# A change to a kernel

A Trainium2 kernel in Tile. Each change is traced through the code before it is run; then its result is given, and at the end why.

## The inputs

From the reference program:

~~~python
kernel_name = 'mk_xattn_ffn_d2_seqx_r4_0a30f8'
~~~

The reference program's inputs, by name, type and shape:

~~~text
x: float32 [16, 112, 256]
ctx_1024: float32 [16, 375, 256]
mask_BxS_bk1: bool [16, 112]
L0_xattn_Wq: float32 [256, 1024]
L0_xattn_Wk: float32 [256, 1024]
L0_xattn_Wv: float32 [256, 1024]
L0_xattn_Wo: float32 [1024, 256]
L0_xattn_bo: float32 [256]
L0_ffn_gate_w: float32 [2, 256]
L0_ffn_w1: float32 [2, 256, 1024]
L0_ffn_b1: float32 [2, 1024]
L0_ffn_w2: float32 [2, 1024, 256]
L0_ffn_b2: float32 [2, 256]
L0_ffn_sw1: float32 [256, 1024]
L0_ffn_sb1: float32 [1024]
L0_ffn_sw2: float32 [1024, 256]
L0_ffn_sb2: float32 [256]
L1_ffn_weight_int8: int8 [256, 256]
L1_ffn_weight_scale: float32 [256, 1]
L1_ffn_bias: float32 [256]
~~~

## The kernel

This version passes the check below. Parts that the changes do not touch are left out, as marked.

~~~python
from collections import deque
from contextlib import ExitStack
import concourse.bass as bass
import concourse.tile as tile
from concourse import bass_isa, mybir
from concourse._compat import with_exitstack
from concourse.masks import make_identity
F32 = mybir.dt.float32
I32 = mybir.dt.int32
BF16 = mybir.dt.bfloat16
I8 = mybir.dt.int8
U8 = mybir.dt.uint8
# ... lines 13 to 15 left out
PSUM = bass.MemoryType.PSUM
P = 128
B, S, D = 16, 112, 256
SK = 375
KC, NKC = 125, 3
# ... lines 21 to 23 left out
DC = D // P
MC = INNER // P
FC = HID // P
GB = 2
NG = B // GB
GT = GB * S
# ... lines 30 to 33 left out
ESCALE = D ** -0.5
ROUND = 1.5 * 2.0**23
UN = 4
UD = INNER // UN
UH = H // UN
QB = S // 4
KB = (SK + 31) // 32
KP = (P, P, SK - 2 * P)
WARM = 4
POOL_PLACES = 7
SORTED = ((0, 8, 128), (8, 12, 112))
NSORT = SORTED[-1][1]
@with_exitstack
def tile_kernel(
    ctx: ExitStack,
# ... lines 49 to 54 stand in the diff
    wv,
    wo,
    bo,
    gate_wt,
    w1,
    b1_t,
    w2,
    b2_t,
    b2_rows,
    sb2_row,
    sw1,
    sb1_t,
    sw2,
    sb2_t,
    wi8_t,
    wscale,
    bias,
    out,
):
    nc = tc.nc
    ctx.enter_context(tc.manual_schedule())
    wpool = ctx.enter_context(tc.tile_pool(name="weights", bufs=1))
    const = ctx.enter_context(tc.tile_pool(name="const", bufs=1))
    ctxp = ctx.enter_context(tc.tile_pool(name="ctx", bufs=3))
    tmp = ctx.enter_context(tc.tile_pool(name="tmp", bufs=2))
    small = ctx.enter_context(tc.tile_pool(name="small", bufs=4))
    first_att = ExitStack()
    awpool = first_att.enter_context(tc.tile_pool(name="att_weights", bufs=1))
    act = first_att.enter_context(tc.tile_pool(name="act", bufs=2))
    dram = ctx.enter_context(tc.tile_pool(name="dram", bufs=1, space=bass.MemoryType.DRAM))
    ps_sc = ctx.enter_context(tc.tile_pool(name="ps_sc", bufs=2, space=PSUM))
    ps_gen = ctx.enter_context(tc.tile_pool(name="ps_gen", bufs=4, space=PSUM))
    def gen(name):
# ... lines 88 to 134 stand in the diff
        act.tile([P, GB * P], F32, tag=f"qT{i}", name=f"qT{i}", bufs=1) for i in range(MC)
    ]
    p_places = [
        act.tile([P, KB * 32], F32, tag=f"p{i}", name=f"p{i}", bufs=1) for i in range(2 * UH - 2)
    ]
    for t in qT_places:
        nc.vector.memset(t, 0.0)
    for t in p_places:
        nc.vector.memset(t[:, SK:], 0.0)
    pi = gen("pi")
    for _ in range(WARM):
        nc.tensor.matmul(pi[:, :SK], idle[:, :P], idle, start=True, stop=True)
    ident = const.tile([P, P], F32, tag="ident", name="ident")
# ... lines 148 to 156 stand in the diff
    negb = const.tile([S, B], F32, tag="negb", name="negb")
    wi_sb = const.tile([P, DC, D], BF16, tag="wi", name="wi")
    def late_constants():
        nc.vector.tensor_tensor(b2sum, b2_sb[:, 0, :], b2_sb[:, 1, :], ALU.add)
        nc.vector.tensor_tensor(b2sum, b2sum, sb2_sb, ALU.add)
        nc.vector.tensor_scalar(negb, mask_sb.bitcast(U8), 1.0, NEG_BIG, ALU.subtract, ALU.mult)
        nc.vector.tensor_copy(wi_sb, wi8_sb.bitcast(I8))
        nc.vector.tensor_tensor(b1_more, b1_sb[:, 1, :], b1_sb[:, 0, :], ALU.subtract)
    b1_more = const.tile([P, FC], F32, tag="b1_more", name="b1_more")
    chains = {}
    places = [0]
    def step(key):
        c = chains[key]
        said = c["steps"].popleft()()
        c["from"] = places[0] + (said if isinstance(said, int) else 0)
        if not c["steps"]:
            del chains[key]
    def pump(count):
        for _ in range(count):
            places[0] += 1
            for key, c in chains.items():
                if c["from"] <= places[0]:
                    step(key)
                    break
    def finish(key):
        while key in chains:
            step(key)
    def chain(key, steps):
        chains[key] = {"steps": deque(steps), "from": 0}
    normed = {}
    def norm(bs, name):
        n = len(bs)
        mv = small.tile([S, n, 2], F32, tag=f"mv{n}", name=f"mv_{name}_{bs[0]}")
        v = small.tile([S, n], F32, tag=f"var{n}", name=f"var_{name}_{bs[0]}")
        y = small.tile([S, n], F32, tag=f"rs_y{n}", name=f"y_{name}_{bs[0]}")
        steps = []
        for i, b in enumerate(bs):
            st = small.tile([S, 6], F32, tag="bn", name=f"bn_{name}_{b}")
            steps.append(lambda st=st, b=b: nc.vector.bn_stats(st, xs[b]))
            steps.append(lambda st=st, i=i: nc.vector.bn_aggr(mv[:, i, :], st))
        def root():
            nc.gpsimd.tensor_scalar(v, mv[:, :, 1], EPS_LN, None, ALU.add)
            nc.gpsimd.tensor_tensor(y, v, half[:, :n], ALU.pow)
            return POOL_PLACES
        steps.append(root)
        def rows(b, i):
            if name == "l1":
                xn = tmp.tile([S, D], F32, tag="xn1", name=f"xn_{name}_{b}")
            else:
                xn = tmp.tile([S, D], F32, tag="xn", name=f"xn_{name}_{b}", bufs=4)
            nc.vector.tensor_scalar(
                xn, xs[b], mv[:, i, 0:1], y[:, i : i + 1], ALU.subtract, ALU.mult
            )
            normed[name, b] = xn
        return steps + [lambda b=b, i=i: rows(b, i) for i, b in enumerate(bs)]
    def transposed(dst, src, name):
        pt = gen(f"pt_{name}")
        for c in range(DC):
            nc.tensor.transpose(
# ... lines 216 to 245 stand in the diff
            nc.tensor.matmul(
                pk[:, :SK],
                wk_sb[:, dc, m * P : (m + 1) * P],
                ctxT[b][:, dc, :],
                start=(dc == 0),
                stop=(dc == DC - 1),
            )
        t = act.tile([P, SK], F32, tag="kT", name=f"kT_{b}_{m}", bufs=2)
        if on_act:
            nc.scalar.copy(t, pk[:, :SK])
        else:
            nc.vector.tensor_copy(t, pk[:, :SK])
        kT[b, m] = t
    def make_v(b, k, cs):
        if cs[0] == 0:
            vv[b, k] = act.tile([P, NKC, UD], F32, tag="v", name=f"v_{b}_{k}", bufs=1)
        pv = gen(f"pv_{b}_{k}_{cs[0]}")
        for n, c in enumerate(cs):
            for dc in range(DC):
                nc.tensor.matmul(
                    pv[: KP[c], n * UD : (n + 1) * UD],
                    ctxT[b][:, dc, c * P : c * P + KP[c]],
                    wv_sb[:, dc, k * UD : (k + 1) * UD],
                    start=(dc == 0),
                    stop=(dc == DC - 1),
                )
        n, kp = len(cs), KP[cs[0]]
        to = vv[b, k][:kp, cs[0] : cs[0] + n, :]
        of = pv[:kp, : n * UD].rearrange("p (c n) -> p c n", c=n)
        if cs[0] == 0:
            nc.scalar.copy(to, of)
        else:
            nc.vector.tensor_copy(to, of)
# ... lines 279 to 290 stand in the diff
            xT0[g] = act.tile([P, DC, GT], F32, tag="xT0", name=f"xT0_{g}", bufs=1)
        transposed(
            xT0[g][:, :, i * S : (i + 1) * S], normed["l0", g * GB + i], f"x0_{g}_{i}"
        )
    def make_q(g, m):
        pq = gen(f"pq_{g}_{m}")
        for dc in range(DC):
            nc.tensor.matmul(
                pq[:, :GT],
                wq_sb[:, dc, m * P : (m + 1) * P],
                xT0[g][:, dc, :],
                start=(dc == 0),
                stop=(dc == DC - 1),
            )
        t = qT_places[(g * MC + m) % len(qT_places)]
        to = t.rearrange("p (a q) -> p a q", q=32)[:, :, :QB]
        of = pq[:, :GT].rearrange("p (a q) -> p a q", q=QB)
# ... lines 308 to 311 left out
        qT[g, m] = t
    probs, pTs, oT = {}, {}, {}
    soft = {}
    def scores(u):
        b, k = divmod(u, UN)
        g, i = divmod(b, GB)
        for j2 in range(2):
            m = 2 * k + j2
            sc = ps_sc.tile([P, 2, 512], F32, tag="sc", name=f"sc_{b}_{m}")
            for j in range(2):
                r = slice(j * DH, (j + 1) * DH)
                nc.tensor.matmul(
                    sc[:, j, :SK],
                    qT[g, m][r, i * P : (i + 1) * P],
                    kT[b, m][r, :],
# ... lines 327 to 329 left out
            nmax = small.tile([P, 2], F32, tag="nmax", name=f"nmax_{b}_{m}")
            nc.vector.tensor_reduce(nmax, sc[:, :, :SK], AX.X, ALU.max, negate=True)
            soft[u, j2] = (sc, nmax)
        probs[u] = []
    def exps(u, j2):
        sc, nmax = soft.pop((u, j2))
        den = small.tile([P, 2], F32, tag="den", name=f"den_{u}_{j2}")
        for j in range(2):
            p = p_places[(u * UH + 2 * j2 + j) % len(p_places)]
            nc.scalar.activation(
                p[:, :SK], sc[:, j, :SK], AF.Exp, bias=nmax[:, j : j + 1], accum_out=den[:, j : j + 1]
            )
            probs[u].append(p)
        soft[u, j2] = den
    def divide(u, j2):
        den = soft.pop((u, j2))
        rden = small.tile([P, 2], F32, tag="rden", name=f"rden_{u}_{j2}")
        nc.vector.reciprocal(rden, den)
        for j in range(2):
            p = probs[u][2 * j2 + j][:, :SK]
            nc.gpsimd.tensor_scalar(p, p, rden[:, j : j + 1], None, ALU.mult)
    def probs_T(p, name, on_act, pool, tag, bufs):
        pt = gen(f"pp_{name}")
        for c in range(NKC):
            nc.tensor.transpose(
                pt[:KC, c * S : (c + 1) * S], p[:, c * KC : (c + 1) * KC], ident[:S, :S]
            )
        t = pool.tile([KC, NKC * S], F32, tag=tag, name=f"pT_{name}", bufs=bufs)
        if on_act:
            nc.scalar.copy(t, pt[:KC, : NKC * S])
        else:
            nc.vector.tensor_copy(t, pt[:KC, : NKC * S])
# ... lines 362 to 370 left out
    def unit_move(u):
        pT = act.tile([P, NKC, 4, UH * 32], F32, tag="pT", name=f"pT_{u}")
        of = blocked.pop(u).rearrange("p (c m) q -> p c m q", m=4)
# ... lines 374 to 381 left out
    def unit_stay(pT, of):
        for i in range(4):
            r = slice(i * 32, (i + 1) * 32)
            nc.scalar.copy(pT[r, :, i, :], of[r, :, i, :])
    def weighted(u):
        b, k = divmod(u, UN)
        if k == 0:
            oT[b] = act.tile([P, MC, S], F32, tag="oT", name=f"oT_{b}", bufs=1)
        pa = gen(f"pa_{b}_{k}")
        pT = pTs.pop(u)
        for j2 in range(2):
            for c in range(NKC):
                for j in range(2):
                    h = 2 * j2 + j
                    nc.tensor.matmul(
# ... lines 397 to 399 left out
                        vv[b, k][: KP[c], c, h * DH : (h + 1) * DH],
                        pT[: KP[c], c, :, h * 32 : h * 32 + QB],
                        start=(c == 0),
                        stop=(c == NKC - 1),
# ... lines 404 to 408 left out
    ffn_in, masked, fin = {}, {}, []
    def attention_out(b):
        po = gen(f"po_{b}")
        for m in range(MC):
            nc.tensor.matmul(
                po[:S, :D], oT[b][:, m, :], big["wo"][:, m, :], start=(m == 0), stop=(m == MC - 1)
            )
        nc.vector.tensor_tensor(xs[b], po[:S, :D], xs[b], ALU.add)
        chain(("l1", b), norm([b], "l1"))
    def ffn_turn(b):
        g, i = divmod(b, GB)
        if i == 0:
            last = g == NG - 1
            pool = fin[0] if last else tmp
            ffn_in[g] = [
                pool.tile([P, DC, GT], F32, tag=f"ffn_x{k}", name=f"ffn_x{k}_{g}", bufs=1)
                for k in range(1 if b < NSORT else 2)
# ... lines 426 to 428 left out
    def gate_scores(b):
        g, i = divmod(b, GB)
        sl = slice(i * S, (i + 1) * S)
        pg = gen(f"pg_{b}")
        for dc in range(DC):
            nc.tensor.matmul(
                pg[:S, :2],
                ffn_in[g][0][:, dc, sl],
# ... lines 437 to 443 left out
    def gate(b):
        gs = gate_scores(b)
        to = small.tile([S, 1], F32, tag="second", name=f"second_{b}")
        nc.vector.tensor_tensor(to, gs[:, 1:2], gs[:, 0:1], ALU.is_gt)
        m1 = tmp.tile([P, D], F32, tag="row", name=f"m1_{b}", bufs=4)[:S]
        nc.gpsimd.tensor_scalar(m1, normed["l1", b], to, None, ALU.mult)
        masked[b] = m1
    def ffn_turn_masked(b):
        g, i = divmod(b, GB)
        transposed(ffn_in[g][1][:, :, i * S : (i + 1) * S], masked[b], f"m1_{b}")
    def sort_gate(b):
        s = sort_of[b]
        gs = gate_scores(b)
        nc.vector.tensor_tensor(second[:, b : b + 1], gs[:, 1:2], gs[:, 0:1], ALU.is_gt)
        if b == s.first:
            nc.vector.tensor_copy(seconds[:, b : b + 1], second[:, b : b + 1])
        else:
            nc.vector.tensor_tensor(
                seconds[:, b : b + 1], seconds[:, b - 1 : b], second[:, b : b + 1], ALU.add
            )
    def sort_place(b):
        s = sort_of[b]
        i = b - s.first
        pr = gen(f"pr_{b}")
        nc.tensor.matmul(
            pr[:S, 0:1], before, second[:, b : b + 1], start=True, stop=(i == 0)
        )
        if i:
            nc.tensor.matmul(
                pr[:S, 0:1], ones[:S, :S], seconds[:, b - 1 : b], start=False, stop=True
            )
        n = small.tile([S, 1], F32, tag="number", name=f"number_{b}")
        nc.vector.scalar_tensor_tensor(
            n, s.mirror[:, i : i + 1], second[:, b : b + 1], s.number[:, i : i + 1], ALU.mult, ALU.add
        )
        nc.vector.tensor_tensor(place[:, b : b + 1], n, pr[:S, 0:1], ALU.subtract)
    def sort_put(b):
        nc.gpsimd.indirect_dma_start(
            sort_of[b].x,
            bass.IndirectOffsetOnAxis(ap=place[:, b : b + 1], axis=0),
# ... lines 484 to 486 left out
    def sort_counts(s):
        pn = gen(f"pn_{s.first}")
        b = s.last - 1
        nc.tensor.matmul(pn[:, 0:1], ones[:S, :], seconds[:, b : b + 1], start=True, stop=True)
        n = small.tile([P, 1], F32, tag="count", name=f"count_{s.first}")
        nc.vector.tensor_copy(n, pn[:, 0:1])
        nc.vector.tensor_scalar(s.which, s.bound, n, None, ALU.is_le)
        nc.vector.tensor_copy(s.index, s.which[0:1, :])
    crow = const.tile([S, 2, D], F32, tag="crow", name="crow")
    def constant_rows():
        rb = small.tile([P, 2, FC], F32, tag="rb", name="rb", bufs=1)
        nc.vector.tensor_scalar(rb, b1_sb, 0.0, None, ALU.max)
        acc = [tmp.tile([P, D], F32, tag="row", name=f"crow{e}", bufs=4) for e in range(2)]
        steps = []
        for f in range(FC):
            for e in range(2):
                w = expert_w[e][1][:, f, :]
                if f == 0:
                    steps.append(
# ... lines 506 to 509 left out
                else:
                    steps.append(
                        lambda e=e, w=w, f=f: nc.vector.scalar_tensor_tensor(
                            acc[e], w, rb[:, e, f : f + 1], acc[e], ALU.mult, ALU.add
                        )
                    )
        steps.append(lambda: nc.vector.tensor_tensor(acc[0], acc[0], acc[1], ALU.subtract))
        steps.append(lambda: nc.vector.tensor_tensor(acc[1][:3], acc[1][:3], b2r_sb, ALU.add))
        constant_rows_acc.append(acc)
        chain("crow", steps)
    constant_rows_acc = []
    def constant_rows_end():
        finish("crow")
        acc = constant_rows_acc.pop()
        pr = gen("pr_c")
        for j, e in enumerate((1, 0)):
            nc.tensor.matmul(
                pr[:S, j * D : (j + 1) * D], ones[:, :S], acc[e], start=True, stop=True
            )
        nc.vector.tensor_copy(crow, pr[:S, : 2 * D].rearrange("p (j d) -> p j d", j=2))
    expert_w = {}
    def load_expert(key, e, part, dma=nc.sync):
        if part == 0:
            t = wpool.tile([P, DC, HID], F32, tag="ew1", name=f"ew1_{key}", bufs=2)
            expert_w[key] = [t, None]
            src = w1
        else:
            t = wpool.tile([P, FC, D], F32, tag="ew2", name=f"ew2_{key}", bufs=2)
# ... lines 538 to 546 stand in the diff
        if part == 0:
            slot_e[s, i] = nc.sync.value_load(s.index[0:1, i : i + 1], min_val=0, max_val=1)
        load_expert((s.first, i), slot_e[s, i], part)
    def slot_rows(s, i):
        t = tmp.tile([P, D], F32, tag="row", name=f"row_{s.first}_{i}", bufs=4)
        nc.sync.dma_start(out=t[: s.slot], in_=s.x[i * s.slot : (i + 1) * s.slot, :])
        slot_of[s, i] = t
    def slot_turn(s, i):
        t = slot_of.pop((s, i))
        n = s.slot
        pt = gen(f"pt_s{s.first}_{i}")
        for c in range(DC):
            nc.tensor.transpose(
                pt[:, c * n : (c + 1) * n], t[:n, c * P : (c + 1) * P], ident[:n, :n]
            )
        xT = tmp.tile([P, DC, P], F32, tag="slot_x", name=f"slot_x{s.first}_{i}", bufs=1)
        nc.scalar.copy(xT[:, :, :n], pt[:, : DC * n].rearrange("p (c s) -> p c s", c=DC))
        b1 = small.tile([P, FC], F32, tag="slot_b1", name=f"slot_b1_{s.first}_{i}", bufs=2)
        nc.vector.scalar_tensor_tensor(
            b1, b1_more, s.which[:, i : i + 1], b1_sb[:, 0, :], ALU.mult, ALU.add
        )
        slot_of[s, i] = (xT, b1)
    class Rows:
        def __init__(self, name, src, parts, wa, ba, wb):
            self.name, self.src, self.parts, self.wa, self.ba, self.wb = name, src, parts, wa, ba, wb
            self.n = src[0].shape[-1] if isinstance(src, list) else src.shape[-1]
            self.acc = ps_sc.tile([P, 2, 512], F32, tag="sc", name=f"acc_{name}")
        def second_layer(self, f, hT):
            n = self.n // self.parts
            for i in range(self.parts):
                nc.tensor.matmul(
                    self.acc[:n, i, :D],
# ... lines 579 to 583 left out
        def run(self):
            behind = deque()
            for f in range(FC):
                ph = gen(f"ph_{self.name}_{f}")
                for dc in range(DC):
                    nc.tensor.matmul(
                        ph[:, : self.n],
                        self.wa[:, dc, f * P : (f + 1) * P],
                        self.src[:, dc, :],
# ... lines 593 to 595 left out
                hT = tmp.tile([P, GT], F32, tag="hT", name=f"hT_{self.name}_{f}", bufs=3)
                to, ba = hT[:, : self.n], self.ba[:, f : f + 1]
                if f % 2:
                    nc.vector.tensor_scalar(to, ph[:, : self.n], ba, 0.0, ALU.add, ALU.max)
                else:
                    nc.scalar.activation(to, ph[:, : self.n], AF.Relu, bias=ba)
                pump(1 + f % 2)
                behind.append((f, hT))
# ... lines 604 to 608 left out
    def shared(g):
        acc = Rows(f"sh{g}", ffn_in[g][0], GB, big["sw1"], sb1_sb, big["sw2"]).run()
        sl = xall[:, g * GB : (g + 1) * GB, :]
        nc.vector.tensor_tensor(sl, acc[:S, :, :D], sl, ALU.add)
        for i in range(GB):
            b = g * GB + i
            nc.gpsimd.tensor_tensor(xs[b], xs[b], crow[:, 0, :], ALU.add)
    def slot_run(s, i):
        xT, b1 = slot_of.pop((s, i))
        wa, wb = expert_w.pop((s.first, i))
        acc = Rows(f"sl{s.first}_{i}", xT[:, :, : s.slot], 1, wa, b1, wb).run()
        y = tmp.tile([P, D], F32, tag="row", name=f"yrow_{s.first}_{i}", bufs=4)
        nc.vector.tensor_copy(y[: s.slot], acc[: s.slot, 0, :D])
        slot_of[s, i] = y
    def slot_store(s, i):
        y = slot_of.pop((s, i))
        nc.sync.dma_start(out=s.y[i * s.slot : (i + 1) * s.slot, :], in_=y[: s.slot])
    got = {}
    def sort_get(b):
        t = tmp.tile([P, D], F32, tag="row", name=f"got_{b}", bufs=4)[:S]
        nc.gpsimd.indirect_dma_start(
            t, None, sort_of[b].y, bass.IndirectOffsetOnAxis(ap=place[:, b : b + 1], axis=0)
        )
        got[b] = t
    def sort_add(b):
        t = got.pop(b)
        steps = [
            lambda: nc.vector.scalar_tensor_tensor(
                t, crow[:, 1, :], second[:, b : b + 1], t, ALU.mult, ALU.add
            ),
            lambda: nc.vector.tensor_tensor(xs[b], xs[b], t, ALU.add),
        ]
        chain(("l2", b), steps + norm([b], "l2"))
    class Experts:
        def __init__(self, g):
            self.g, self.n, self.before = g, 0, None
            self.acc = None
            xT, m1T = ffn_in[g]
            self.steps = []
            for k, (src, wa, ba, wb) in enumerate(
                (
                    (xT, big["sw1"], sb1_sb, big["sw2"]),
                    (m1T, expert_w["last", 1][0], b1_sb[:, 1, :], expert_w["last", 1][1]),
                    (xT, expert_w["last", 0][0], b1_sb[:, 0, :], expert_w["last", 0][1]),
                )
            ):
                self.steps += [(k, f, src, wa, ba, wb) for f in range(FC)]
        def second_layer(self, n, hT):
            _, f, _, _, _, wb = self.steps[n]
            for dc in range(DC):
                nc.tensor.matmul(
# ... lines 660 to 663 left out
                    stop=(n == len(self.steps) - 1),
                )
        def run(self, count):
# ... lines 667 to 669 left out
            for _ in range(count):
                n = self.n
                if n == len(self.steps):
                    return
                k, f, src, wa, ba, wb = self.steps[n]
# ... lines 675 to 677 left out
                ph = gen(f"ph_{g}_{n}")
                for dc in range(DC):
                    nc.tensor.matmul(
                        ph[:, :GT],
                        wa[:, dc, f * P : (f + 1) * P],
                        src[:, dc, :],
# ... lines 684 to 686 left out
                hT = tmp.tile([P, GT], F32, tag="hT", name=f"hT_{g}_{n}", bufs=3)
                if n % 2:
                    nc.vector.tensor_scalar(hT, ph[:, :GT], ba[:, f : f + 1], 0.0, ALU.add, ALU.max)
                else:
                    nc.scalar.activation(hT, ph[:, :GT], AF.Relu, bias=ba[:, f : f + 1])
                pump(1 + n % 2)
                if self.before is not None:
                    self.second_layer(n - 1, self.before)
                self.before = hT
                self.n += 1
        def end(self):
            g = self.g
            self.second_layer(len(self.steps) - 1, self.before)
            yT = []
            for dc in range(DC):
                t = tmp.tile([P, GT], F32, tag="hT", name=f"yT_{g}_{dc}", bufs=3)
                nc.scalar.activation(t, self.acc[:, dc, :GT], AF.Identity, bias=b2sum[:, dc : dc + 1])
                yT.append(t)
            self.yT = yT
        def add(self):
            g, yT = self.g, self.yT
            for i in range(GB):
                b = g * GB + i
                py = gen(f"py_{b}")
                for dc in range(DC):
                    nc.tensor.transpose(
                        py[:S, dc * P : (dc + 1) * P], yT[dc][:, i * S : (i + 1) * S], ident
                    )
                nc.vector.tensor_tensor(xs[b], py[:S, :D], xs[b], ALU.add)
            for i in range(GB):
                chain(("l2", g * GB + i), norm([g * GB + i], "l2"))
    xT2, es, rdens, aT = {}, {}, {}, {}
    def second_1(b):
        xT2[b] = tmp.tile([P, DC, S], F32, tag="xT2", name=f"xT2_{b}", bufs=1)
        finish(("l2", b))
        transposed(xT2[b], normed["l2", b], f"x2_{b}")
    def second_2(b):
        pe = gen(f"pe_{b}")
        for dc in range(DC):
            nc.tensor.matmul(
                pe[:S, :SK], xT2[b][:, dc, :], ctxT2[b][:, dc, :], start=(dc == 0), stop=(dc == DC - 1)
            )
        e = tmp.tile([S, SK], F32, tag="e", name=f"e_{b}", bufs=1)
        nc.vector.tensor_scalar(e, pe[:S, :SK], ESCALE, negb[:, b : b + 1], ALU.mult, ALU.add)
# ... lines 731 to 733 left out
        nc.scalar.activation(e, e, AF.Exp, bias=nmax, accum_out=den)
        rdens[b] = den
        es[b] = e
    def second_3(b):
        aT[b] = probs_T(es[b], f"l2_{b}", b % 2 == 0, tmp, "aT", 1)
    def second_4(b):
        pa = gen(f"pa2_{b}")
        for c in range(NKC):
            nc.tensor.matmul(
                pa[:S, :D],
                aT[b][:, c * S : (c + 1) * S],
                ctx_nat[b][:, c, :],
                start=(c == 0),
                stop=(c == NKC - 1),
# ... lines 748 to 750 left out
        nc.vector.scalar_tensor_tensor(xs[b], pa[:S, :D], rden, xs[b], ALU.mult, ALU.add)
    amax = const.tile([S, B], F32, tag="amax", name="amax")
    x3T = []
    def third_norm(bs):
        chain(("l3", bs[0]), norm(bs, "l3"))
    def third(bs):
        finish(("l3", bs[0]))
        for b in bs:
            if b < NSORT:
                t = tmp.tile([P, DC, S], F32, tag="x3s", name=f"x3s_{b}", bufs=1)
# ... lines 761 to 763 left out
                transposed(x3T[0][:, b, :, :], normed["l3", b], f"x3_{b}")
        for b in bs:
            nc.vector.tensor_reduce(
                amax[:, b : b + 1], normed["l3", b], AX.X, ALU.max, apply_absolute_value=True
            )
            nc.gpsimd.tensor_tensor(xs[b], xs[b], bias_bc, ALU.add)
    q_norm(0, True)
    class Sorted:
        def __init__(self, first, last, slot):
            self.first, self.last, self.slot = first, last, slot
            self.tokens = (last - first) * S
            assert self.tokens % slot == 0
            self.slots = self.tokens // slot + 1
            rows = self.slots * slot
# ... lines 778 to 819 stand in the diff
    sb1_sb = small_const(sb1_t, "sb1")
# ... lines 821 to 832 stand in the diff
    def at(u, f, *a):
        extra[u].append((f, a))
    def mid(u, f, *a):
# ... lines 836 to 847 stand in the diff
        at(u0 + UN + 3, ffn_turn, b)
        if b < NSORT:
            mid(u0 + UN + 4, sort_gate, b)
            at(u0 + UN + 4, sort_place, b)
            at(u0 + UN + 5, sort_put, b)
# ... lines 853 to 859 stand in the diff
        for i in range(GB):
            mid(g * GU + 4, q_turn, g + 1, i)
        for k in range(UN):
            for m in (2 * k, 2 * k + 1):
                at((g + 1) * GU - UN + k, make_q, g + 1, m)
# ... lines 865 to 873 stand in the diff
        at(4 + e, load_expert, e, e, 1, nc.scalar)
    at(7, constant_rows)
    mid(9, constant_rows_end)
    experts = {}
    blocks = set()
    for g in range(NSORT // GB):
        u = (g + 1) * GU + UN
        at(u, shared, g)
        blocks.add(u)
    for s in sorts:
        u = s.last * UN + UN
        at(u, sort_counts, s)
        u += 2
        for i in range(s.slots):
            mid(u + i - (i < 2), slot_weights, s, i, 0)
            at(u + i - (i < 2), slot_weights, s, i, 1)
            mid(u + i, slot_rows, s, i)
            mid(u + i + 1, slot_turn, s, i)
            at(u + i + 1, slot_run, s, i)
            blocks.add(u + i + 1)
# ... lines 894 to 903 stand in the diff
            at(u + 1, second_4, b)
            at(u + 1, third_norm, [b])
            mid(u + 3, third, [b])
# ... lines 907 to 919 stand in the diff
        nb, nk = divmod(u + 1, UN)
        vb, vk = divmod(u - 2, UN)
        has_s = u < NU
        has_k = u + 1 < NU
        has_t = 0 <= u - 1 < NU
        has_v = 0 <= u - 2 < NU
        has_w = 0 <= u - 3 < NU
        after_block = u - 1 in blocks
        if has_w and after_block:
            weighted(u - 3)
        if has_t:
            unit_T(u - 1, 0)
            unit_T(u - 1, 1)
        if has_s:
            scores(u)
            exps(u, 0)
            exps(u, 1)
        if has_w and not after_block:
            weighted(u - 3)
        if has_t:
            unit_T(u - 1, 2)
            unit_T(u - 1, 3)
            stay = unit_move(u - 1)
# ... lines 943 to 950 stand in the diff
        if has_v:
            make_v(vb, vk, (0, 1))
        pump(4)
        for f, a in middle[u]:
            f(*a)
        if has_s:
            divide(u, 1)
        if work:
            work()
        pump(4)
        if has_k:
# ... lines 962 to 967 stand in the diff
            pump(2)
    g6, g7 = NG - 2, NG - 1
    for u in range(NU):
        unit(u)
    first = Experts(g6)
    first.run(2)
    for u in range(NU, NU + 3):
        unit(u, lambda: first.run(2))
        first.run(2)
    first_att.close()
    fin.append(ctx.enter_context(tc.tile_pool(name="final", bufs=1)))
# ... lines 979 to 987 stand in the diff
        ffn_turn(b)
        for f, a in rest[: len(rest) // 2]:
            f(*a)
        rest = rest[len(rest) // 2 :]
    first.run(2)
    for f, a in rest:
        f(*a)
    gate(B - 2)
    first.run(1)
    gate(B - 1)
    ffn_turn_masked(B - 2)
# ... lines 999 to 1007 stand in the diff
    )
    first.add()
    last = Experts(g7)
    last.run(3)
    b0, b1 = g6 * GB, g7 * GB
    work = [
        lambda: second_1(b0),
        lambda: (second_2(b0), second_1(b0 + 1)),
        lambda: second_3(b0),
        lambda: (second_4(b0), second_2(b0 + 1)),
        lambda: (second_3(b0 + 1), third_norm([b0])),
        lambda: second_4(b0 + 1),
        lambda: (third([b0]), third_norm([b0 + 1])),
# ... lines 1021 to 1023 left out
    for f in work:
        last.run(2)
        f()
    last.run(len(last.steps))
    last.end()
    last.add()
    for key in list(chains):
        finish(key)
    for f in (second_1, second_2, second_3, second_4):
        for i in range(GB):
            f(b1 + i)
    third_norm([b1, b1 + 1])
    third([b1, b1 + 1])
    amax1 = const.tile([S, 1], F32, tag="amax1", name="amax1")
    nc.vector.tensor_reduce(amax1, amax, AX.X, ALU.max)
    pm = gen("pm")
    nc.tensor.transpose(pm[:1, :S], amax1, ident[:S, :S])
    top = const.tile([1, 1], F32, tag="top", name="top")
    nc.vector.tensor_reduce(top, pm[:1, :S], AX.X, ALU.max)
    pb = gen("pb")
    nc.tensor.matmul(pb[:, :1], ones[0:1, :], top, start=True, stop=True)
    xscale = const.tile([P, 1], F32, tag="xscale", name="xscale")
    nc.vector.tensor_scalar(xscale, pb[:, :1], 1.0 / 127.0, EPS_Q, ALU.mult, ALU.max)
    rscale = const.tile([P, 1], F32, tag="rscale", name="rscale")
    nc.vector.reciprocal(rscale, xscale)
    wsx = fin[0].tile([S, 2, D], F32, tag="wsx", name="wsx")
# ... lines 1050 to 1052 left out
    def quantized(pair):
        t = x3T[0][:, 2 * pair : 2 * pair + 2, :, :]
        nc.vector.tensor_scalar(t, t, rscale, ROUND, ALU.mult, ALU.add)
        xi = fin[0].tile([P, 2, DC, S], BF16, tag="xi", name=f"xi_{pair}", bufs=3)
        nc.scalar.add(xi, t, -ROUND)
        pf = gen(f"pf_{pair}")
        for j in range(2):
            for c in range(DC):
                nc.tensor.matmul(
                    pf[:S, j * D : (j + 1) * D],
# ... lines 1063 to 1068 left out
    def stored(pair):
        y = fin[0].tile([S, 2, D], F32, tag="y", name=f"y_{pair}", bufs=3)
        nc.vector.tensor_tensor(
            y, pfs[pair][:S, : 2 * D].rearrange("p (j d) -> p j d", j=2), wsx, ALU.mult
        )
        nc.gpsimd.tensor_tensor(y, y, xall[:, 2 * pair : 2 * pair + 2, :], ALU.add)
        nc.sync.dma_start(
            out=out[2 * pair : 2 * pair + 2].rearrange("b s d -> s b d"), in_=y
        )
    for pair in range(B // 2 + 1):
        if pair < B // 2:
            quantized(pair)
        if pair > 0:
            stored(pair - 1)
def kernel(**inputs):
    import numpy as np
    import concourse.bacc as bacc
    from concourse.bass_utils import run_bass_kernel_spmd
    def columns(a, lead):
# ... lines 1088 to 1112 stand in the diff
        "bias": a["L1_ffn_bias"],
    }
    nc = bacc.Bacc("TRN2", target_bir_lowering=False, num_devices=1)
    arrays, args = {}, []
    for name, v in laid.items():
        v = np.ascontiguousarray(v)
        if v.dtype.itemsize == 1:
            v = v.view(np.int32)
        arrays[f"in_{name}"] = v
        args.append(
            nc.dram_tensor(f"in_{name}", v.shape, mybir.dt.from_np(v.dtype), kind="ExternalInput").ap()
        )
    out = nc.dram_tensor("out_0", (B, S, D), F32, kind="ExternalOutput").ap()
    with tile.TileContext(nc) as tc:
# ... lines 1127 to 1129 left out
~~~

## The check

Each version is built for the chip and then run in the instruction-level simulator with its race detector on. The run must end, and the outputs must be finite and agree with the reference within bounds. A version can fail by a data race, a semaphore race, a deadlock, NaN or inf, wrong values, a read of memory that it has not written, or a refusal by the build. The simulator fills memory that was never written with NaN and refuses most reads of bytes that still belong to an earlier tile. Tile gives a tile its slot at its first write; tiles of one tag take their slots in the order in which the code first writes them, while other ready work may be reordered; a deadlock over slots is found when the kernel is built. The race detector takes semaphore waits and drains, with what follows from them, as order. Queue order serves between TensorE's matmuls and transposes, except in the row-tile case below; on another engine it does not order a compute instruction's write after an earlier compute instruction's read, whatever the distance. It also counts as data races, when nothing orders them, two engines on one PSUM bank and 32-partition quadrant, reads included; two matmuls from different row tiles of one tiling mode into one bank and quadrant; and two Pool instructions in which different Q7 cores both read or both write the same 16 partitions, the cores being counted from each operand's start partition. A wait on an engine's compute instruction covers its earlier compute instructions. Most reads of SBUF or PSUM bytes last written under another tensor's name are refused, padding included.

## Change 1, to the kernel above

~~~diff
--- before.py
+++ after.py
@@ -49,6 +49,7 @@
     tc: tile.TileContext,
     x,
     ctx_in,
+    ctx_t,
     mask_t,
     wq,
     wk,
@@ -88,47 +89,45 @@
         return ps_gen.tile([P, 512], F32, tag="gen", name=name)
     xall = const.tile([S, B, D], F32, tag="x", name="x")
     xs = [xall[:, b, :] for b in range(B)]
-    ctx_nat = {}
-    def load_ctx(b, again=False):
-        t = ctxp.tile([KC, NKC, D], F32, tag="ctx_nat", name=f"ctx{b}_{int(again)}", bufs=4)
+    ctx_nat, ctxT, ctxT2 = {}, {}, {}
+    def load_ctx(b):
+        pool, bufs = (ctxp, 3) if b < NSORT else (fin[0], B - NSORT)
+        t = pool.tile([KC, NKC, D], F32, tag="ctx_nat", name=f"ctx{b}", bufs=bufs)
         nc.sync.dma_start(out=t, in_=ctx_in[b].rearrange("(c p) d -> p c d", p=KC))
         ctx_nat[b] = t
-    def weight(src, name, dma, parts=1, pool=wpool):
-        rows, cols = src.shape
-        t = pool.tile([P, rows // P, cols], F32, tag=name, name=name)
-        view = src.rearrange("(c p) n -> p c n", p=P)
-        step = cols // parts
-        for i in range(parts):
-            sl = slice(i * step, (i + 1) * step)
-            dma.dma_start(out=t[:, :, sl], in_=view[:, :, sl])
+    def load_ctxT(b, dma=nc.sync):
+        ctxT[b] = ctxp.tile([P, DC, SK], F32, tag="ctxT", name=f"ctxT{b}")
+        dma.dma_start(out=ctxT[b], in_=ctx_t[b])
+    def load_ctxT2(b):
+        pool, bufs = (ctxp, 3) if b < NSORT else (fin[0], B - NSORT)
+        ctxT2[b] = pool.tile([P, DC, SK], F32, tag="ctxT_2", name=f"ctxT2_{b}", bufs=bufs)
+        nc.sync.dma_start(out=ctxT2[b], in_=ctx_t[b])
+    def weight(src, name, dma, pool=wpool):
+        t = pool.tile(list(src.shape), F32, tag=name, name=name)
+        dma.dma_start(out=t, in_=src)
         return t
-    t = ctxp.tile([KC, NKC, D], F32, tag="ctx_nat", name="ctx0_0", bufs=4)
-    view = ctx_in[0].rearrange("(c p) d -> p c d", p=KC)
-    nc.scalar.dma_start(out=t[:S], in_=view[:S])
-    nc.sync.dma_start(out=xall[:, 0:2, :], in_=x[0:2].rearrange("b s d -> s b d"))
-    nc.sync.dma_start(out=t[S:], in_=view[S:])
-    ctx_nat[0] = t
-    ones = const.tile([P, P], F32, tag="ones", name="ones")
-    nc.vector.memset(ones, 1.0)
-    nc.scalar.activation(ones[0:1, 0:1], ones[0:1, 1:2], AF.Identity)
+    nc.sync.dma_start(out=xall[:, 0:2, :], in_=x[:, 0:2, :])
+    load_ctxT(0, nc.scalar)
     first_w = {
         n: awpool.tile([P, DC, INNER], F32, tag=n, name=n) for n in ("wk", "wq", "wv")
     }
     for k in range(UN):
         sl = slice(k * UD, (k + 1) * UD)
         for n, src, dma in (("wk", wk, nc.sync), ("wq", wq, nc.scalar), ("wv", wv, nc.sync)):
-            dma.dma_start(
-                out=first_w[n][:, :, sl], in_=src.rearrange("(c p) n -> p c n", p=P)[:, :, sl]
-            )
-        if k == 1:
-            load_ctx(1)
+            dma.dma_start(out=first_w[n][:, :, sl], in_=src[k])
+        if k == 0:
+            ones = const.tile([P, P], F32, tag="ones", name="ones")
+            nc.vector.memset(ones, 1.0)
+            nc.scalar.activation(ones[0:1, 0:1], ones[0:1, 1:2], AF.Identity)
     wk_sb, wq_sb, wv_sb = (first_w[n] for n in ("wk", "wq", "wv"))
-    nc.sync.dma_start(out=xall[:, 2:4, :], in_=x[2:4].rearrange("b s d -> s b d"))
+    def more_loads():
+        load_ctxT(1)
+        nc.sync.dma_start(out=xall[:, 2:4, :], in_=x[:, 2:4, :])
     def rest_of_x():
-        nc.scalar.dma_start(out=xall[:, 4:, :], in_=x[4:].rearrange("b s d -> s b d"))
+        nc.scalar.dma_start(out=xall[:, 4:, :], in_=x[:, 4:, :])
     big = {}
     def load_big(name, src):
-        big[name] = weight(src, name, nc.scalar, 1, awpool if name == "wo" else wpool)
+        big[name] = weight(src, name, nc.scalar, awpool if name == "wo" else wpool)
     idle = tmp.tile([P, SK], F32, tag="e", name="idle", bufs=1)
     nc.vector.memset(idle, 0.0)
     qT_places = [
@@ -148,9 +147,13 @@
     make_identity(nc, ident)
     half = const.tile([S, GB], F32, tag="half", name="half")
     nc.gpsimd.memset(half, -0.5)
+    late_loads = {}
+    def load_late(*names):
+        for n in names:
+            late_loads.pop(n)()
     def row_to_all(src, name):
         t = const.tile([S, D], F32, tag=name, name=name)
-        nc.gpsimd.dma_start(out=t, in_=src.partition_broadcast(S))
+        late_loads[name] = lambda: nc.gpsimd.dma_start(out=t, in_=src.partition_broadcast(S))
         return t
     bo_bc = row_to_all(bo, "bo")
     b2sum = const.tile([P, DC], F32, tag="b2sum", name="b2sum")
@@ -216,30 +219,7 @@
                 pt[:, c * S : (c + 1) * S], src[:, c * P : (c + 1) * P], ident[:S, :S]
             )
         nc.scalar.copy(dst, pt[:, : DC * S].rearrange("p (c s) -> p c s", c=DC))
-    ctxT, ctxT2, kT, vv, qT, xT0 = {}, {}, {}, {}, {}, {}
-    def ctxT_part(b, dc):
-        if dc == 0:
-            ctxT[b] = ctxp.tile([P, DC, SK], F32, tag="ctxT", name=f"ctxT{b}")
-        pt = gen(f"pc_{b}_{dc}")
-        for c in range(NKC):
-            nc.tensor.transpose(
-                pt[:, c * KC : (c + 1) * KC],
-                ctx_nat[b][:, c, dc * P : (dc + 1) * P],
-                ident[:KC, :KC],
-            )
-        if b == 0:
-            nc.scalar.copy(ctxT[b][:, dc, :], pt[:, :SK])
-        else:
-            nc.vector.tensor_copy(ctxT[b][:, dc, :], pt[:, :SK])
-    def ctxT_keep(b):
-        nc.sync.dma_start(out=ctxT_d[b], in_=ctxT[b])
-    def ctxT_again(b):
-        if b < NSORT:
-            t = ctxp.tile([P, DC, SK], F32, tag="ctxT_2", name=f"ctxT2_{b}", bufs=2)
-        else:
-            t = fin[0].tile([P, DC, SK], F32, tag="ctxT_2", name=f"ctxT2_{b}", bufs=B - NSORT)
-        nc.sync.dma_start(out=t, in_=ctxT_d[b])
-        ctxT2[b] = t
+    kT, vv, qT, xT0 = {}, {}, {}, {}
     def make_kT(b, m, on_act):
         pk = gen(f"pk_{b}_{m}")
         for dc in range(DC):
@@ -279,12 +259,14 @@
     def q_norm(g, at_once=False):
         bs = list(range(g * GB, (g + 1) * GB))
         steps = norm(bs, "l0")
-        steps.append(
-            lambda: [nc.gpsimd.tensor_tensor(xs[b], xs[b], bo_bc, ALU.add) for b in bs]
-        )
+        if not at_once:
+            steps.append(lambda: add_bo(bs))
         chain(("l0", g), steps)
         if at_once:
             finish(("l0", g))
+    def add_bo(bs):
+        for b in bs:
+            nc.gpsimd.tensor_tensor(xs[b], xs[b], bo_bc, ALU.add)
     def q_turn(g, i):
         finish(("l0", g))
         if i == 0:
@@ -538,9 +520,9 @@
             expert_w.setdefault(key, [None, None])[1] = t
             src = w2
         if isinstance(e, int):
-            src = src[e].rearrange("(c p) n -> p c n", p=P)
+            src = src[e]
         else:
-            src = src[bass.ds(e, 1)].rearrange("e (c p) n -> p (e c) n", p=P)
+            src = src[bass.ds(e, 1)].rearrange("e p c n -> p (e c) n")
         dma.dma_start(out=t, in_=src)
     slot_of, slot_e = {}, {}
     def slot_weights(s, i, part):
@@ -778,42 +760,43 @@
             name = f"s{first}"
             self.x = dram.tile([rows, D], F32, tag=f"x_{name}", name=f"x_{name}")
             self.y = dram.tile([rows, D], F32, tag=f"y_{name}", name=f"y_{name}")
-            nc.gpsimd.dma_start(
+            late_loads[name] = lambda: nc.gpsimd.dma_start(
                 out=self.x.rearrange("(s p) d -> p s d", p=slot),
                 in_=idle[:slot, :D].unsqueeze(1).to_broadcast([slot, self.slots, D]),
             )
             n = last - first
             self.number = const.tile([S, n], F32, tag=f"number_{name}", name=f"number_{name}")
             self.mirror = const.tile([S, n], F32, tag=f"mirror_{name}", name=f"mirror_{name}")
-            nc.gpsimd.iota(
-                self.number, [[S, n]], base=0, channel_multiplier=1,
-                allow_small_or_imprecise_dtypes=True,
-            )
-            nc.gpsimd.iota(
-                self.mirror, [[-S, n]], base=rows - 1, channel_multiplier=-1,
-                allow_small_or_imprecise_dtypes=True,
-            )
             self.bound = const.tile([P, self.slots], F32, tag=f"bound_{name}", name=f"bound_{name}")
-            nc.gpsimd.iota(
-                self.bound, [[-slot, self.slots]], base=self.tokens, channel_multiplier=0,
-                allow_small_or_imprecise_dtypes=True,
-            )
             self.which = const.tile([P, self.slots], F32, tag=f"which_{name}", name=f"which_{name}")
             self.index = const.tile([1, self.slots], I32, tag=f"index_{name}", name=f"index_{name}")
+        def numbers(self):
+            n, rows = self.last - self.first, self.slots * self.slot
+            for t, pattern, base, each in (
+                (self.number, [S, n], 0, 1),
+                (self.mirror, [-S, n], rows - 1, -1),
+                (self.bound, [-self.slot, self.slots], self.tokens, 0),
+            ):
+                nc.gpsimd.iota(
+                    t, [pattern], base=base, channel_multiplier=each,
+                    allow_small_or_imprecise_dtypes=True,
+                )
     sorts = [Sorted(*a) for a in SORTED]
     sort_of = {b: s for s in sorts for b in range(s.first, s.last)}
     before = const.tile([S, S], F32, tag="before", name="before")
-    nc.gpsimd.affine_select(
-        before, ones[:S, :S], [[1, S]], ALU.is_gt, 0.0, base=0, channel_multiplier=-1
-    )
+    def sort_numbers():
+        nc.gpsimd.affine_select(
+            before, ones[:S, :S], [[1, S]], ALU.is_gt, 0.0, base=0, channel_multiplier=-1
+        )
+        for s in sorts:
+            s.numbers()
     second = const.tile([S, NSORT], F32, tag="second", name="second")
     seconds = const.tile([S, NSORT], F32, tag="seconds", name="seconds")
     place = const.tile([S, NSORT], I32, tag="place", name="place")
-    ctxT_d = dram.tile([B, P, DC, SK], F32, tag="ctxT_d", name="ctxT_d")
     x3T_d = dram.tile([NSORT, P, DC, S], F32, tag="x3T_d", name="x3T_d")
     def small_const(src, name, dtype=F32):
         t = const.tile(list(src.shape), dtype, tag=name, name=name)
-        nc.gpsimd.dma_start(out=t, in_=src)
+        late_loads[name] = lambda: nc.gpsimd.dma_start(out=t, in_=src)
         return t
     gw_sb = small_const(gate_wt, "gate")
     b1_sb = small_const(b1_t, "b1")
@@ -821,12 +804,16 @@
     b2_sb = small_const(b2_t, "b2")
     sb2_sb = small_const(sb2_t, "sb2")
     b2r_sb = const.tile([3, D], F32, tag="b2_rows", name="b2_rows")
-    nc.gpsimd.dma_start(out=b2r_sb[:2], in_=b2_rows)
-    nc.gpsimd.dma_start(out=b2r_sb[2:], in_=sb2_row)
+    late_loads["b2_rows"] = lambda: (
+        nc.gpsimd.dma_start(out=b2r_sb[:2], in_=b2_rows),
+        nc.gpsimd.dma_start(out=b2r_sb[2:], in_=sb2_row),
+    )
     mask_sb = small_const(mask_t, "mask", I32)
     bias_bc = row_to_all(bias, "bias")
     wi8_sb = tmp.tile([P, DC, D // 4], I32, tag="row", name="wi8", bufs=4)
-    nc.gpsimd.dma_start(out=wi8_sb, in_=wi8_t.rearrange("(c p) n -> p c n", p=P))
+    late_loads["wi"] = lambda: nc.gpsimd.dma_start(
+        out=wi8_sb, in_=wi8_t.rearrange("(c p) n -> p c n", p=P)
+    )
     NU = B * UN
     extra = [[] for _ in range(NU + 8)]
     middle = [[] for _ in range(NU + 8)]
@@ -836,12 +823,8 @@
         middle[u].append((f, a))
     for b in range(B):
         u0 = b * UN
-        if b + 1 < B:
-            at(u0, ctxT_part, b + 1, 0)
-            at(u0 + 1, ctxT_part, b + 1, 1)
-            at(u0 + 2, ctxT_keep, b + 1)
         if b + 2 < B:
-            at(u0 + 2, load_ctx, b + 2)
+            at(u0 + 2, load_ctxT, b + 2)
         at(u0 + UN + 2, attention_out, b)
         if b >= B - GB:
             continue
@@ -853,7 +836,6 @@
             continue
         mid(u0 + UN + 4, gate, b)
         at(u0 + UN + 4, ffn_turn_masked, b)
-    at(0, ctxT_keep, 0)
     GU = GB * UN
     for g in range(NG - 1):
         at(g * GU + 2, q_norm, g + 1)
@@ -865,9 +847,19 @@
     for k in range(1, UN):
         for m in (2 * k, 2 * k + 1):
             mid(k - 1, make_q, 0, m)
-    at(1, late_constants)
+    at(0, more_loads)
     at(0, load_big, "wo", wo)
     at(1, rest_of_x)
+    at(1, load_late, "bo")
+    at(3, load_late, "gate", "b1", "sb1")
+    at(3, add_bo, range(GB))
+    at(4, load_late, *(f"s{s.first}" for s in sorts))
+    at(5, sort_numbers)
+    at(5, load_late, "b2", "sb2")
+    at(6, load_late, "b2_rows")
+    at(9, load_late, "mask", "bias")
+    at(10, load_late, "wi")
+    at(12, late_constants)
     at(2, load_big, "sw1", sw1)
     at(3, load_big, "sw2", sw2)
     for e in range(2):
@@ -894,10 +886,10 @@
             mid(u + i + 2, slot_store, s, i)
         u += s.slots + 3
         for b in range(s.first, s.last):
-            mid(u - 2, sort_get, b)
-            at(u, load_ctx, b, True)
+            at(u - 2, sort_get, b)
+            at(u - 2, load_ctxT2, b)
+            at(u - 1, load_ctx, b)
             mid(u - 1, sort_add, b)
-            mid(u - 1, ctxT_again, b)
             mid(u, second_1, b)
             at(u, second_2, b)
             mid(u + 1, second_3, b)
@@ -907,13 +899,11 @@
             u += 1
     for j, e in enumerate((1, 0)):
         for part in range(2):
-            mid(NU - 3 + j, load_expert, ("last", e), e, part)
-    for dc in range(DC):
-        ctxT_part(0, dc)
+            mid(NU - 5 + 2 * j + part, load_expert, ("last", e), e, part)
     make_kT(0, 0, True)
-    make_kT(0, 1, True)
     for i in range(GB):
         q_turn(0, i)
+    make_kT(0, 1, True)
     for m in range(2):
         make_q(0, m)
     def unit(u, work=None):
@@ -943,8 +933,6 @@
         pump(3)
         if has_k:
             make_kT(nb, 2 * nk, True)
-        if has_t:
-            unit_stay(*stay)
         if has_s:
             divide(u, 0)
         pump(3)
@@ -962,6 +950,8 @@
             make_kT(nb, 2 * nk + 1, True)
         if has_v:
             make_v(vb, vk, (2,))
+        if has_t:
+            unit_stay(*stay)
         pump(4)
         for f, a in extra[u]:
             f(*a)
@@ -979,9 +969,9 @@
     x3T.append(fin[0].tile([P, B, DC, S], F32, tag="x3T", name="x3T"))
     ws_bc = fin[0].tile([S, D], F32, tag="wscale", name="wscale")
     nc.gpsimd.dma_start(out=ws_bc, in_=wscale.partition_broadcast(S))
-    for i in range(GB):
-        load_ctx(g6 * GB + i, True)
-        ctxT_again(g6 * GB + i)
+    for b in range(NSORT, NSORT + 2):
+        load_ctxT2(b)
+        load_ctx(b)
     rest = [(f, a) for u in range(NU + 3, NU + 8) for f, a in middle[u] + extra[u]]
     for b in range(B - GB, B):
         first.run(3)
@@ -999,9 +989,9 @@
     first.run(1)
     ffn_turn_masked(B - 1)
     first.end()
-    for i in range(GB):
-        load_ctx(g7 * GB + i, True)
-        ctxT_again(g7 * GB + i)
+    for b in range(NSORT + 2, B):
+        load_ctxT2(b)
+        load_ctx(b)
     nc.sync.dma_start(
         out=x3T[0][:, :NSORT, :, :].rearrange("p b c s -> p b (c s)"),
         in_=x3T_d.rearrange("b p c s -> p b (c s)"),
@@ -1088,25 +1078,30 @@
         a = a.reshape(*lead, -1, P)
         return np.moveaxis(a, -1, 0)
     a = {k: np.asarray(v) for k, v in inputs.items()}
+    def on_partitions(a, parts=1):
+        a = a.reshape(*a.shape[:-2], -1, P, parts, a.shape[-1] // parts)
+        a = np.moveaxis(a, (-2, -3, -4), (-4, -3, -2))
+        return a.squeeze(-4) if parts == 1 else a
     laid = {
-        "x": a["x"],
+        "x": a["x"].transpose(1, 0, 2),
         "ctx": a["ctx_1024"],
+        "ctx_t": on_partitions(a["ctx_1024"].transpose(0, 2, 1)),
         "mask_t": a["mask_BxS_bk1"].T,
-        "wq": a["L0_xattn_Wq"],
-        "wk": a["L0_xattn_Wk"],
-        "wv": a["L0_xattn_Wv"],
-        "wo": a["L0_xattn_Wo"],
+        "wq": on_partitions(a["L0_xattn_Wq"], UN),
+        "wk": on_partitions(a["L0_xattn_Wk"], UN),
+        "wv": on_partitions(a["L0_xattn_Wv"], UN),
+        "wo": on_partitions(a["L0_xattn_Wo"]),
         "bo": a["L0_xattn_bo"],
         "gate_wt": columns(a["L0_ffn_gate_w"], (2,)).transpose(0, 2, 1),
-        "w1": a["L0_ffn_w1"],
+        "w1": on_partitions(a["L0_ffn_w1"]),
         "b1_t": columns(a["L0_ffn_b1"], (2,)),
-        "w2": a["L0_ffn_w2"],
+        "w2": on_partitions(a["L0_ffn_w2"]),
         "b2_t": columns(a["L0_ffn_b2"], (2,)),
         "b2_rows": a["L0_ffn_b2"],
         "sb2_row": a["L0_ffn_sb2"].reshape(1, -1),
-        "sw1": a["L0_ffn_sw1"],
+        "sw1": on_partitions(a["L0_ffn_sw1"]),
         "sb1_t": columns(a["L0_ffn_sb1"], ()),
-        "sw2": a["L0_ffn_sw2"],
+        "sw2": on_partitions(a["L0_ffn_sw2"]),
         "sb2_t": columns(a["L0_ffn_sb2"], ()),
         "wi8_t": a["L1_ffn_weight_int8"].T,
         "wscale": a["L1_ffn_weight_scale"].reshape(-1),
~~~

### Trace

1. The hunks in order.
   - Signature: adds `ctx_t`.
   - Loads: `ctx_nat` goes to 3 buffers (or `fin`, 4). `load_ctxT` and `load_ctxT2` read `ctx_t`. Weight and `x` slices come prearranged, and `ones` moves.
   - `late_loads` and `row_to_all`: the DMAs become closures run later.
   - PE transposes of the context, `ctxT_keep` and `ctxT_again` go.
   - `q_norm`: `add_bo` is split out.
   - `load_expert`: new source indexing.
   - `Sorted`: the fill and iotas are deferred; `ctxT_d` is dropped; constants are deferred.
   - Schedule: new `at` places; `sort_get`, `load_ctxT2`, `load_ctx` and the last experts move.
   - Prologue: `make_kT(0, 1)` moves. `unit_stay` moves after `make_v(..., (2,))`.
   - Tail loads for b 12 to 15 and host layouts change.

2. Host layout. `on_partitions` reshapes (256, N) to (2, 128, parts, N/parts). The moveaxis puts parts first, then P, then chunk, so the result is (parts, P, C, n). With one part the squeeze at -4 leaves (P, C, N), or (2, P, C, N) for `w1`. Row d = c*128+p, as the old `"(c p) n -> p c n"` gave. `ctx_t` is (16, 128, 2, 375), and `ctxT[b]` is [128, 2, 375]. Key order is natural, matching the old columns `c * KC + key`. `wk[k]` is [128, 2, 256] against `first_w[n][:, :, sl]`. `x` is (S, B, D), so `x[:, 0:2, :]` fits. `laid` puts `ctx_t` third, as the signature does. Values agree.

3. `src[bass.ds(e, 1)].rearrange("e p c n -> p (e c) n")`: can e and c merge? The e step is P*C*N and the c step is N, so they are not uniform in general, where the old form's were. But e has size 1, so the merged dim is just c with step N, and the access is representable. How the builder's rearrange treats it is not printed. The dims give [128, 2, HID] or [128, FC, D], equal to `t`. This remains a small build risk without a printed fault.

4. Who writes each deferred constant before its read, in traced order?
   - `bo` at 1. The first `add_bo` reads are group 1's chain from unit 2 and group 0's at 3. `attention_out(0)` is at 0+4+2 = 6, after the add. The norm of group 0 reads `xs` in the prologue, before the add, so the normed value is without `bo`, as before.
   - `gate`, `b1`, `sb1` at 3; `sort_gate(0)` is mid 8, `constant_rows` at 7, `shared(0)` at 12.
   - Fill of `s.x` at 4, numbers at 5; `sort_place(0)` at 8, `sort_put(0)` at 9.
   - `b2`, `sb2` at 5, `mask` at 9, `wi` at 10; `late_constants` at 12. `b2_rows` at 6 precedes `constant_rows` at 7.
   - `bias` at 9; `third` is past unit 50. `negb` and `b1_more` are read first past 38.
   Keys popped: bo, gate, b1, sb1, s0, s8, b2, sb2, b2_rows, mask, bias, wi. Each was stored once. Every read follows its write in trace order, and Tile adds the waits.

5. Does `idle` survive until its read at unit 4? Its tag `e` has one buffer. The next `e` tile is in `second_2`, first at unit 49. The slot passes after the fill has read, so this closes.

6. Tag `row`, 4 buffers. Formerly `wi8` came first; now the first writes are crow0, crow1 (7 on), then `wi8` (10). `constant_rows_end` is mid 9, and `late_constants` reads `wi8` at 12. Slot rows begin at 38. Later, sort 1 has last 8: 36+2 = 38, 8 slots, then u = 49, so b 0..7 have u 49..56. Sort 2: 52+2 = 54, 5 slots, u = 62..65. `sort_get(7)` is now the end of unit 54, after row 0. The order is got6, row0, got7, row1, yrow0, m1_12, row2. row2 takes got7's place; `second_1(7)` in mid 56 finishes that chain ahead of `slot_rows(2)`, since sort 1's entries were appended first. m1_12 takes row0's place, read by `slot_turn(0)` in mid 55. No cyclic wait. `sort_get(0)` at 47 follows the last `slot_store`, mid 47, so all of `s.y` is written first.

7. `ctxT`, three buffers. `load_ctxT(b+2)` comes at 4b+2 and takes the slot of b-1. The last reader of b-1 is `make_v(b-1, 3, ...)` at unit 4(b-1)+3+2 = 4b+1, earlier. First trips: ctxT0 is loaded in the prologue, ctxT1 by `more_loads` at 0, and `make_kT(1, 0)` is in unit 3. Last: b = 13 loads ctxT15 at 54, with `make_kT(15, 0)` in unit 59.

8. `ctx_nat` and `ctxT_2`. For sorted b: `load_ctxT2` at u-2, `load_ctx` at u-1, `second_2` at u, `second_4` at u+1. b+3 loads its `ctxT_2` at u+1, after `second_2(b)`, and its `ctx_nat` at u+2, after `second_4(b)`. No load waits on a later instruction. For b 12..15 `fin[0]` has four buffers, and these calls follow `fin.append`. All b 0..15 are loaded before use.

9. Space. In `ctxp` before: 4*3072 + 5*3008 = 27,328 bytes; after: 3*3072 + 6*3008 = 27,264. `fin` grows by 4*3072 = 12,288, in room that the closed attention pools held. Four weight tiles of 8,192 plus printed activation tiles of about 40 KB exceed the printed final tiles, near 54 KB. This closes.

10. Last experts at mid 59, 60, 61, 62. Sort 2's slot i runs at 55+i. Part 0 at 59 takes the `ew1` slot of i = 3, run at 58. Part 1 at 60 does so for `ew2`. At 61 and 62 the slots of i = 4, run at 59, are free. No later reader holds them.

11. `unit_stay` later in the unit: does `of` live long enough, and does holding it block anything? `blocked` holds 12 blocks of 128 fp32, 6,144 bytes per partition, over one PSUM bank, so it is no `gen` tile. Its next tile is written by `unit_T` of the next unit. pT is read by `weighted` two units on. `stay` is still set under `has_t`. Its allocation is left out, but the order read-then-write holds.

12. Engines: deferred iotas and `affine_select` stay on Pool with SBUF operands. The `ones` memset precedes its ACT read and the first matmul with it. Removed context transposes only free `gen` banks. The removed DRAM round trip leaves no reader of `ctxT_d`.

13. No fault follows. The riskiest new access is the dynamic expert slice with the merged size-1 dim, closed by its size of one. Next is the late `wi8` in tag `row`, closed by its read at 12, before the slot rows at 38. The forecast is a pass.

Verdict before the run: it passes the check (chance of passing: 86 in 100).

### Result

The version deadlocked.

~~~text
DeadlockException: Deadlock detected!
Tile xn_l3_1_6386 (needed by I-6387, InstTensorScalarPtr from kernel.py::210) is waiting for a slot of tag 'xn' of pool 'tmp' (bufs=4); all of that tag's slots are held by xn_l0_14_6235, xn_l0_15_6239, xn_l2_3_6359, xn_l3_0_6292.
Tile pt_x0_7_0_6460 (needed by I-6461, InstMatmult from kernel.py::218) is waiting for a slot of tag 'gen' of pool 'ps_gen' (bufs=4); all of that tag's slots are held by pa_12_1_6407, pg_11_6452, pk_13_2_6436, pv_12_2_0_6446.
If the tiles on a line above must be live at the same time, raise bufs= for their tag or give some of them another tag.
  line 1121, in kernel: with tile.TileContext(nc) as tc:
~~~

## Trying a fix

`pump(2)` stands inside the loop over `extra[u]`, so each added entry advances the chains. After `third_norm([1])` in unit 51 there were 6 places: itself, `load_ctx`, `second_2`. The change makes 10: itself, `second_2(2)`, `load_ctx(3)`, `sort_get(4)`, `load_ctxT2(4)`. The chain's root runs at place 3; with `POOL_PLACES` 7 its row write comes at 10, now before `scores(52)`. VectorE waits there for an `xn` slot. `exps` lacks `nmax`, so ScalarE cannot copy out pk_13_2 and pv_12_2_0. With pa_12_1 and pg_11 they fill `gen`, and pt_x0_7_0, which would free xn_l0_14, waits. The repair must return to 6 places. Moving both context loads to `middle`, which pumps nothing, does so without a fifth `xn` buffer and keeps `sort_get` later.

~~~diff
--- before.py
+++ after.py
@@ -888,6 +888,6 @@
         for b in range(s.first, s.last):
             at(u - 2, sort_get, b)
-            at(u - 2, load_ctxT2, b)
-            at(u - 1, load_ctx, b)
+            mid(u - 2, load_ctxT2, b)
+            mid(u - 1, load_ctx, b)
             mid(u - 1, sort_add, b)
             mid(u, second_1, b)
~~~

The row write of xn_l3_1 moves back to the second `pump(3)` of unit 52, behind both reductions and the copy of pk_13_2. ScalarE can then free pk_13_2 and pv_12_2_0, and pt_x0_7_0 gets a bank. The loads still follow `second_2(b-3)` at u-3 and `second_4(b-3)` at u-2; no space is added. Five `xn` tiles still meet four slots, so this rests on order. A fault in the tail, hidden so far, is the main risk. Chance of passing: 77 in 100.

The patched version passed the check.

The run confirms that moving both context loads to `middle` removes the deadlock and that the tail hid no second fault for the check; the patched version was not run on a chip. It cures the fault by putting the row write of xn_l3_1 back behind `scores(52)`. The try's "must return to 6 places" was stricter than was shown: with any count under 10 the row write at place 10 comes after `scores(52)`, and only 6 was run. Which engines empty pa_12_1 and pg_11 stands in left-out lines; the message shows only that they hold their banks. It gives up only the two loads' places in `extra`. Five `xn` tiles still meet four slots, so two more `at` entries behind `third_norm([1])` in unit 51 could bring the fault back; a fifth buffer should remove that dependence for these five tiles, if space allows.

## Why change 1 failed

Tile gives a slot at the first write, and an engine's queue runs in order. Under `tc.manual_schedule()` a write that waits for a slot must therefore not stand, in its engine's queue, ahead of work that leads to that slot's release. Before the change the fifth `xn` was also asked for before `q_turn`, but after `nmax`, so ScalarE could go on emptying banks. No `bufs` count protected these lines; the number of pumps did.

On a chip. The build stops while the instructions are being ordered, so no program exists and nothing reaches a chip.

The trace in hindsight. No step visited tag `xn` or counted pumps. Step 1 listed `sort_get`, `load_ctxT2` and `load_ctx` as schedule moves only; step 12 said "Removed context transposes only free `gen` banks", which left out that their `at` entries also pumped the chains. The indent of `pump(2)` shows it. Step 6 tested only tag `row`, and step 8 only the tags being loaded.

A list of the live `xn` tiles would have pointed at units 51 and 52: `q_norm(7)` at 50 fills two slots until `q_turn` in mid 52, while `second_1(3)` and `third([0])` free the other two in the same list, behind it. The place of the next row step against `scores(52)` was then the thing to count. The finding in step 13 rested on value and lifetime checks without this order. The patched version passed with `xn` still at four buffers, so the order of that step was enough to decide the case.

To carry over. When a change adds, removes or moves entries in a list whose loop also pumps background chains, recount the places and re-check which tiles of each chain's tag are live, and which engine's queue a blocked write would hold up.
